# A change to a kernel

A Trainium2 kernel in raw Bass. Each change is traced through the code before it is run; then its result is given, and at the end why.

## The inputs

From the reference program:

~~~python
kernel_name = 'mk_decoder_postln_d2_seqx_r8_e2c3ec'
~~~

The reference program's inputs, by name, type and shape:

~~~text
x: float32 [8, 100, 128]
ctx_1024: float32 [8, 1444, 128]
L0_attn_in_proj_w: float32 [512, 128]
L0_attn_conv_w: float32 [256, 4]
L0_attn_conv_b: float32 [256]
L0_attn_x_proj_w: float32 [40, 256]
L0_attn_dt_proj_w: float32 [256, 8]
L0_attn_dt_proj_b: float32 [256]
L0_attn_A_log: float32 [256, 16]
L0_attn_D: float32 [256]
L0_attn_conv_wb: float32 [256, 4]
L0_attn_conv_bb: float32 [256]
L0_attn_x_proj_wb: float32 [40, 256]
L0_attn_dt_proj_wb: float32 [256, 8]
L0_attn_dt_proj_bb: float32 [256]
L0_attn_A_b_log: float32 [256, 16]
L0_attn_D_b: float32 [256]
L0_attn_out_proj_w: float32 [128, 256]
L0_xattn_Wq: float32 [128, 128]
L0_xattn_bq: float32 [128]
L0_xattn_Wk: float32 [128, 128]
L0_xattn_bk: float32 [128]
L0_xattn_Wv: float32 [128, 128]
L0_xattn_bv: float32 [128]
L0_xattn_Wo: float32 [128, 128]
L0_xattn_bo: float32 [128]
L0_ffn_w_freq_real: float32 [128, 128]
L0_ffn_w_freq_imag: float32 [128, 128]
L0_ffn_bias: float32 [128]
L1_attn_Wq: float32 [128, 128]
L1_attn_bq: float32 [128]
L1_attn_Wk: float32 [128, 32]
L1_attn_bk: float32 [32]
L1_attn_Wv: float32 [128, 32]
L1_attn_bv: float32 [32]
L1_attn_Wo: float32 [128, 128]
L1_attn_bo: float32 [128]
L1_xattn_Wq: float32 [128, 512]
L1_xattn_Wk: float32 [128, 512]
L1_xattn_Wv: float32 [128, 512]
L1_xattn_Wo: float32 [512, 128]
L1_xattn_bo: float32 [128]
L1_ffn_router_prob: float32 [4, 256, 4]
L1_ffn_norm_w: float32 [128]
L1_ffn_norm_b: float32 [128]
L1_ffn_q_w: float32 [128, 128]
L1_ffn_q_b: float32 [128]
L1_ffn_k_w: float32 [128, 128]
L1_ffn_k_b: float32 [128]
L1_ffn_v_w: float32 [128, 128]
L1_ffn_v_b: float32 [128]
L1_ffn_o_w: float32 [128, 128]
L1_ffn_o_b: float32 [128]
~~~

## The kernel

This version passes the check below. Parts that the changes do not touch are left out, as marked.

~~~python
from contextlib import ExitStack
import numpy as np
import concourse.bass as bass
from concourse import mybir
F32 = mybir.dt.float32
BF16 = mybir.dt.bfloat16
ALU = mybir.AluOpType
ACT = mybir.ActivationFunctionType
X_AXIS = mybir.AxisListType.X
D = 128
B, L = 8, 100
T = B * L
HT = T // 2
S = 1444
NST, DR, NC = 16, 8, 4
KT = 12
KC = [(0, 512), (512, 512), (1024, 420)]
# ... lines 18 to 24 left out
def build(nc, a):
    with ExitStack() as ctx:
        def sb(name, shape, dt=F32):
            return ctx.enter_context(nc.sbuf_tensor(name, shape, dt))
        def sem(name):
            return ctx.enter_context(nc.semaphore(name))
# ... lines 31 to 36 left out
        wts = {}
# ... lines 38 to 41 left out
        arena = sb("arena", [128, ARENA_W])
        PS = ctx.enter_context(nc.psum_tensor("ps", [128, 8, 512], F32))
        def carve(at):
            pos = [at]
# ... lines 46 to 56 left out
        ld = {g: sem("ld_" + g) for g in LOADS}
        z_ready, mean_ready, cent_ready, sq_ready = sem("z_ready"), sem("mean_ready"), sem("cent_ready"), sem("sq_ready")
        var_ready, ln_ready, rstd_ready, x_ready = sem("var_ready"), sem("ln_ready"), sem("rstd_ready"), sem("x_ready")
        op_done = sem("op_done")
        out_stored = sem("out_stored")
        ctx_ld = [sem("ctx_loaded0"), sem("ctx_loaded1")]
# ... lines 63 to 76 left out
        def act_ln(k):
# ... lines 78 to 80 left out
            for j in range(2):
                nc.scalar.wait_ge(var_ready, 2 * (k - 1) + j + 1)
                nc.scalar.activation(half(SQ, j), PS[:, 2 + j, 0:HT], ACT.Ln, bias=wts["eps"][:, 0:1]).then_inc(ln_ready, 1)
                nc.scalar.wait_ge(ln_ready, 2 * (k - 1) + j + 1)
                nc.scalar.activation(half(SQ, j), half(SQ, j), ACT.Exp, scale=-0.5).then_inc(rstd_ready, 1)
        def dve_residual(k, bias):
            for j in range(2):
                nc.vector.wait_ge(op_done, 2 * (k - 1) + j + 1)
                if bias is None:
                    ins = nc.vector.tensor_tensor(half(Z, j), PS[:, 4 + j, 0:HT], half(X[(k - 1) % 2], j), ALU.add)
                else:
                    ins = nc.vector.scalar_tensor_tensor(out=half(Z, j), in0=PS[:, 4 + j, 0:HT], scalar=bias,
# ... lines 93 to 124 left out
        inproj, xp_ready, pads, sz_ready = sem("inproj"), sem("xp_ready"), sem("pads_zero"), sem("sz_ready")
        tap0, conv_dve, u_ready = sem("tap0"), sem("conv_dve"), sem("u_ready")
        xproj, bc_hi, bc_r1, bc_mid, bc_ready, dtr_ready = sem("xproj"), sem("bc_hi"), sem("bc_r1"), sem("bc_mid"), sem("bc_ready"), sem("dtr_ready")
        dtproj, sp_act, relu_ready, dt_ready, dtu_ready = sem("dtproj"), sem("sp_act"), sem("relu_ready"), sem("dt_ready"), sem("dtu_ready")
        sel_ready, aexp, aneg, diag_ready = sem("sel_ready"), sem("aexp"), sem("aneg"), sem("diag_ready")
        dec_zeroed, b_copied = sem("dec_zeroed"), sem("b_copied")
        dec_ready, win_ready, scanned, g_ready = sem("dec_ready"), sem("win_ready"), sem("scanned"), sem("g_ready")
        b_ready, c_ready, y_added, yz_ready = sem("b_bcast"), sem("c_bcast"), sem("y_added"), sem("yz_ready")
        def pe_mamba():
# ... lines 134 to 164 left out
            def bcast(bank, which, d, done):
                for j in range(2):
                    m = nc.tensor.matmul(PS[:, bank + j, 0:HT], which, BC[d][:, j * HT:(j + 1) * HT], start=True, stop=True)
# ... lines 168 to 204 left out
        def tap(d, h, k):
            at = k if d == 0 else 2 * (NC - 1) - k
            return XP[h][:, :, at:at + L]
        def by_batch(v):
            return v.rearrange("p (b l) -> p b l", b=B)
        def act_mamba():
            nc.scalar.wait_ge(ld["mamba"], 16 * LOADS["mamba"])
            for h in range(2):
                nc.scalar.wait_ge(inproj, h + 1)
                nc.scalar.wait_ge(pads, 2)
                for j in range(2):
                    i = nc.scalar.activation(interior(h)[:, 4 * j:4 * j + 4, :], PS[:, 2 * h + j, 0:HT].rearrange("p (b l) -> p b l", b=4), ACT.Copy)
# ... lines 217 to 221 left out
            for d in range(2):
                for h in range(2):
                    nc.scalar.activation(by_batch(CACC[d][h]), tap(d, h, 0), ACT.Identity,
                                         bias=wts["conv_b"][:, 2 * d + h:2 * d + h + 1], scale=wts["conv_w"][:, 4 * (2 * d + h):4 * (2 * d + h) + 1]).then_inc(tap0, 1)
            nc.scalar.activation(SEL, wts["sel32"][:, :].unsqueeze(2).broadcast_to([128, 2 * NST, 128]), ACT.Copy).then_inc(sel_ready, 1)
# ... lines 227 to 232 left out
            for d in range(2):
                nc.scalar.wait_ge(xproj, d + 1)
                nc.scalar.activation(two(BC[d]), PS[:, 2 * d:2 * d + 2, 0:HT], ACT.Copy).then_inc(bc_hi, 1)
                nc.scalar.activation(two(DTR[d])[32:32 + DR], PS[32:32 + DR, 2 * d:2 * d + 2, 0:HT], ACT.Copy).then_inc(dtr_ready, 1)
            for d in range(2):
                for h in range(2):
# ... lines 239 to 241 left out
                    nc.scalar.activation(two(v), PS[:, 4 + 2 * h:6 + 2 * h, 0:HT], ACT.Abs, bias=wts["dt_b"][:, n:n + 1]).then_inc(sp_act, 1)
# ... lines 243 to 245 left out
                    nc.scalar.activation(v, v, ACT.Ln, bias=wts["one"][:, 0:1]).then_inc(sp_act, 1)
            nc.scalar.wait_ge(aneg, 1)
            def copy_b(m_, k):
# ... lines 249 to 251 left out
                nc.scalar.activation(two(BSB[k]), PS[:, 0:2, 0:HT], ACT.Copy).then_inc(b_copied, 1)
# ... lines 253 to 296 left out
                        if k > 1:
                            nc.vector.wait_ge(conv_dve, (NC - 1) * n + k - 1)
                        c = by_batch(CACC[d][h])
                        nc.vector.scalar_tensor_tensor(out=c, in0=tap(d, h, k), scalar=wts["conv_w"][:, 4 * n + k:4 * n + k + 1],
                                                       in1=c, op0=ALU.mult, op1=ALU.add).then_inc(conv_dve, 1)
            nc.vector.wait_ge(aexp, 1)
            nc.vector.tensor_scalar(ANEG, ANEG, -1.0, None, ALU.mult).then_inc(aneg, 1)
            for d in range(2):
                nc.vector.wait_ge(bc_hi, d + 1)
                nc.vector.wait_ge(dtr_ready, d + 1)
                if d == 1:
                    nc.vector.wait_ge(bc_ready, 1)
                nc.vector.tensor_tensor(two(R1)[64:128], PS[64:128, 2 * d:2 * d + 2, 0:HT], two(BC[d])[64:128], ALU.subtract).then_inc(bc_r1, 1)
                nc.vector.wait_ge(bc_r1, d + 1)
                nc.vector.tensor_copy(BC[d][64:128], R1[64:128]).then_inc(bc_mid, 1)
                nc.vector.wait_ge(bc_mid, d + 1)
                nc.vector.tensor_tensor(BC[d][96:128], R1[96:128], BC[d][96:128], ALU.subtract).then_inc(bc_ready, 1)
            for d in range(2):
                for h in range(2):
                    n = 2 * d + h
                    nc.vector.wait_ge(sp_act, 3 * n + 1)
                    nc.vector.tensor_scalar(two(DT[d][h]), PS[:, 4 + 2 * h:6 + 2 * h, 0:HT], wts["dt_b"][:, n:n + 1], 0.0, ALU.add, ALU.max).then_inc(relu_ready, 1)
                    nc.vector.wait_ge(sp_act, 3 * n + 3)
                    nc.vector.wait_ge(relu_ready, n + 1)
                    nc.vector.tensor_tensor(DT[d][h], DT[d][h], CACC[d][h], ALU.add).then_inc(dt_ready, 1)
                    nc.vector.wait_ge(dt_ready, n + 1)
                    nc.vector.tensor_tensor(DTU[d][h], DT[d][h], U[d][h], ALU.mult).then_inc(dtu_ready, 1)
            for d in range(2):
                with nc.vector.Fori(0, NST // 2) as pair:
                    for k in range(2):
                        m_ = pair * 2 + (k + d * NST)
                        for h in range(2):
                            nc.vector.wait_ge(dec_ready, 2 * m_ + h + 1)
                            nc.vector.wait_ge(win_ready, 2 * m_ + h + 1)
                            nc.vector.wait_ge(g_ready, 2 * m_ + h + 1)
                            if d == 0:
                                i = nc.vector.tensor_tensor_scan(H[h], DEC[d][h], WIN[k][h], 0.0, ALU.mult, ALU.add)
                            else:
                                i = nc.vector.tensor_tensor_scan(H[h][:, ::-1], DEC[d][h][:, ::-1], WIN[k][h][:, ::-1], 0.0, ALU.mult, ALU.add)
                            i.then_inc(scanned, 1)
                        nc.vector.wait_ge(c_ready, m_ + 1)
                        for h in range(2):
                            nc.vector.wait_ge(y_added, 2 * m_ + h + 1)
                            nc.vector.wait_ge(scanned, 2 * m_ + h + 5)
                            nc.vector.tensor_tensor(two(G[h]), two(H[h]), PS[:, 2:4, 0:HT], ALU.mult).then_inc(g_ready, 1)
            nc.vector.wait_ge(y_added, 2 + 4 * NST)
            nc.vector.wait_ge(sz_ready, 2)
            for h in range(2):
                nc.vector.tensor_tensor(two(YZ[h]), two(SZ[h]), PS[:, 4 + 2 * h:6 + 2 * h, 0:HT], ALU.mult).then_inc(yz_ready, 1)
            dve_residual(1, None)
        f32, b16 = carve(0)
        KST = [b16(8 * S).rearrange("p (g n) -> p g n", g=8) for _ in range(2)]
        VA = [f32(KT * 256).rearrange("p (t g n) -> p t g n", t=KT, g=8) for _ in range(2)]
        PT = [f32(16 * L) for _ in range(2)]
        K32, KR = f32(S), f32(S)
        KH = [b16(S) for _ in range(2)]
        KP = [None, b16(S), b16(S)]
        QM = [b16(16 * L) for _ in range(2)]
        QS = [b16(16 * L) for _ in range(2)]
        ONE_ROW = b16(S)
        Q32, QR = f32(T), f32(T)
        QP = [b16(T) for _ in range(3)]
        ACC0 = f32(4 * T).rearrange("p (i n) -> p i n", i=4)
        AS, RD = f32(HT), f32(HT)
        TILES = -(-16 * L // 128)
        TLAST = 16 * L - 128 * (TILES - 1)
        MX, MXC = f32(TILES * 3).rearrange("p (t c) -> p t c", c=3), f32(TILES)
        MB = b16(128)
        DH0 = 8.0 ** -0.5
        QDMA = 16 * 2 * len(TERMS)
        UNITS = 4 * KT
        MAXU = 3 * TILES
        JOBS = {2: dict(V0=(0, 0), V1=(1, 0), V2=(0, 1), K0=(1, 1), K1=(0, 2), K2=(1, 2), M=(0, 3), D=(1, 3)),
                1: dict(V0=(0, 0), V1=(1, 0), V2=(0, 1), M=(1, 1), D=(0, 2)),
                0: dict(D=(1, -2))}
        PRO = 5
        V_AT, K_AT, M_AT, MAX_KT = (0, 1, 2), (3, 4, 5), 10, 10
        q_mm, q_cut, q_hi, qp_st, qs_zero = sem("q_mm"), sem("q_cut"), sem("q_hi"), sem("q_parts_stored"), sem("stack_zero")
        qs_ld, mrow_ld = sem("qs_loaded"), sem("mrow_loaded")
        qm_ready, run_max, ones_ld = sem("qm_ready"), sem("run_max"), sem("ones_loaded")
# ... lines 377 to 383 stand in the diff
        den_mm, rd_ready, accn_ready = sem("den_mm"), sem("rd_ready"), sem("accn_ready")
# ... lines 385 to 390 stand in the diff
            return 1 if 4 * kt + g < MAXU and kt < MAX_KT else 0
        def steps(engine, body):
            with engine.Fori(0, B // 2 - 1) as pair:
                for u in range(2):
                    body(pair * 2 + u, u, 2)
            body(B - 2, 0, 1)
            body(B - 1, 1, 0)
        def waits(engine, *pairs):
            for _, n in pairs:
                if not isinstance(n, int):
                    engine.lower_val(n)
            for semaphore, n in pairs:
                engine.wait_ge(semaphore, n)
        def own_register(engine, value):
            if isinstance(value, int):
                return value
            r = engine.alloc_register(f"own_{nc.next_id()}")
            engine.reg_mov(r, value)
            return engine.snap(r)
        def loads_until(b, u, n):
            return (b - u) * (n // 2) + n
        def pe_k(c, u, bank, free):
            at, n = KC[c]
            nc.tensor.wait_ge(job_free[bank], free)
            nc.tensor.matmul(PS[:, 6 + bank, 0:n], wts["l0_wk"][:, :], CT[u][:, at:at + n], start=True, stop=True).then_inc(k_mm, 1)
        def pe_v(c, u, bank, free):
            nc.tensor.wait_ge(job_free[bank], free)
            for i in range(4):
                n = rows(4 * c + i)
                at = (4 * c + i) * 128
                m = nc.tensor.matmul(PS[0:n, 6 + bank, i * 128:i * 128 + 128], CT[u][:, at:at + n], wts["l0_wv"][:, :], start=True, stop=True)
            m.then_inc(v_mm, 1)
        def pe_max(unit, u, b):
            t, c = unit // 3, unit % 3
            at, n = KC[c]
            m = 128 if t < TILES - 1 else TLAST
            if unit < 3:
                nc.tensor.wait_ge(k_high, b * 3 + c + 1)
            if unit == 0:
                nc.tensor.wait_ge(qm_ready, b + 1)
            nc.tensor.wait_ge(mx_read, b * MAXU + unit + 1)
            nc.tensor.matmul(PS[0:m, 3 + unit % 2, 0:n], QM[u][:, t * 128:t * 128 + m], KH[u][:, at:at + n], start=True, stop=True).then_inc(mx_mm, 1)
        def pe_mt(b, bank, free):
            nc.tensor.wait_ge(mxc_ready, b + 1)
            nc.tensor.wait_ge(job_free[bank], free)
            nc.tensor.transpose(PS[0:TILES, 6 + bank, 0:128], MXC, wts["ident"][:, :]).then_inc(mt_mm, 1)
        def pe_xattn0():
            pe_x(1)
# ... lines 439 to 458 stand in the diff
                    nc.tensor.wait_ge(acc_free, b + 1)
                nc.tensor.wait_ge(exp_done, b * UNITS + (4 * kt + 4 + 3))
                for p in range(8):
                    r, j = p // 4, p % 4
                    m = nc.tensor.matmul(PS[32 * j:32 * j + 32, 5, 2 * L * r:2 * L * (r + 1)], VA[u][:, kt, p, :], PT[kt % 2][:, p * 2 * L:(p + 1) * 2 * L],
                                         start=(kt == 0 and r == 0), stop=(kt == KT - 1), skip_group_check=True)
                m.then_inc(pt_free, 1)
            def body(b, u, more):
                nxt = 0
                following = own_register(nc.tensor, b + 1)
                nc.tensor.wait_ge(qs_ld, b * QDMA + QDMA)
                nc.tensor.wait_ge(mrow_ld, b * 32 + 32)
                for kt in range(KT):
                    n = rows(kt)
                    if kt % 4 == 0:
                        nc.tensor.wait_ge(kst_ld[u][kt // 4], loads_until(b, u, 96))
                    for g in range(4):
                        unit = 4 * kt + g
                        nc.tensor.wait_ge(exp_done, b * UNITS + unit + 1)
                        for i in range(2):
                            p = 2 * g + i
                            m = nc.tensor.matmul(PS[0:n, unit % 3, i * 2 * L:(i + 1) * 2 * L], KST[u][0:97, p, kt * 128:kt * 128 + n], QS[u][0:97, p * 2 * L:(p + 1) * 2 * L],
                                                 start=(i == 0), stop=True, skip_group_check=True)
                        m.then_inc(unit_done, 1)
                        if more:
                            for _ in range(max_units(kt, g)):
                                pe_max(nxt, 1 - u, following)
                                nxt += 1
                    if kt > 0:
                        pv(b, u, kt - 1)
                    if more and kt in V_AT:
                        pe_v(V_AT.index(kt), 1 - u, *job(f"V{V_AT.index(kt)}", b, more))
                    if more == 2 and kt in K_AT:
                        if kt == K_AT[0]:
                            nc.tensor.wait_ge(ctx_ld[u], ctx_count(b, u) + 16)
                        pe_k(K_AT.index(kt), u, *job(f"K{K_AT.index(kt)}", b, more))
                    if more and kt == M_AT:
                        pe_mt(b + 1, *job("M", b, more))
                pv(b, u, KT - 1)
                bank, free = job("D", b, more)
                nc.tensor.wait_ge(acc_free, b + 2)
                nc.tensor.wait_ge(job_free[bank], free)
                nc.tensor.matmul(PS[:, 6 + bank, 0:HT], wts["seld"][:, :], AS, start=True, stop=True).then_inc(den_mm, 1)
            steps(nc.tensor, body)
            pe_out(ACC0, wts["l0_wo"], accn_ready, B + 1, 4)
        def ctx_count(b, u):
            return loads_until(b, u, 16)
        def pe_out(acc, w, ready, count, n):
            nc.tensor.wait_ge(ready, count)
            for j in range(2):
                for i in range(n):
                    m = nc.tensor.matmul(PS[:, 4 + j, 0:HT], w[:, i, :], acc[:, i, j * HT:(j + 1) * HT], start=(i == 0), stop=(i == n - 1))
                m.then_inc(op_done, 1)
        def act_kev(c, kb, u, bank, free):
            at, n = KC[c]
            nc.scalar.wait_ge(k_mm, kb * 3 + c + 1)
# ... lines 515 to 534 stand in the diff
                    nc.scalar.wait_ge(pt_free, b * KT + kt + 1)
                    for g in range(4):
                        unit = 4 * kt + g
                        nc.scalar.wait_ge(unit_done, b * UNITS + unit + 1)
                        nc.scalar.activation(PT[kt % 2][0:n, g * HT:(g + 1) * HT], PS[0:n, unit % 3, 0:HT], ACT.Exp).then_inc(exp_done, 1)
                    if more == 2 and kt in K_AT:
                        act_kev(K_AT.index(kt), b + 2, u, *job(f"K{K_AT.index(kt)}", b, more))
                    if more and kt == M_AT:
                        bank, free = job("M", b, more)
                        nc.scalar.wait_ge(mt_mm, b + 2)
                        nc.scalar.wait_ge(mrow_ld, b * 32 + 32)
                        nc.scalar.activation(MB[0:TILES, :], PS[0:TILES, 6 + bank, 0:128], ACT.Copy).then_inc(job_free[bank], 1)
                bank, free = job("D", b, more)
                nc.scalar.wait_ge(den_mm, b + 1)
                nc.scalar.wait_ge(accn_ready, b + 1)
                nc.scalar.activation(RD, PS[:, 6 + bank, 0:HT], ACT.Ln).then_inc(job_free[bank], 1)
                nc.scalar.wait_ge(job_free[bank], free + 1)
                nc.scalar.activation(RD, RD, ACT.Exp, scale=-1.0).then_inc(rd_ready, 1)
            steps(nc.scalar, body)
# ... lines 554 to 560 stand in the diff
                nc.gpsimd.wait_ge(k_cut, kb * 9 - 9 + 3 * c + 3)
            nc.gpsimd.tensor_tensor(KR[:, sl], K32[:, sl], KH[u][:, sl], ALU.subtract).then_inc(k_cut, 1)
            nc.gpsimd.tensor_tensor(KP[1][:, sl], K32[:, sl], KH[u][:, sl], ALU.subtract).then_inc(k_cut, 1)
            nc.gpsimd.wait_ge(k_cut, kb * 9 + 3 * c + 2)
            nc.gpsimd.tensor_tensor(KP[2][:, sl], KR[:, sl], KP[1][:, sl], ALU.subtract).then_inc(k_cut, 1)
        def pool_xattn0():
            def block_queries(b, u):
                nc.gpsimd.tensor_tensor(QM[u].rearrange("p (h n) -> p h n", h=16), QP[0][:, bass.ds(b * L, L)].unsqueeze(1).broadcast_to([128, 16, L]),
# ... lines 569 to 580 stand in the diff
                    block_queries(b + 2, u)
                    for c in range(3):
                        pool_kcut(c, b + 2, u, *job(f"K{c}", b, more))
                nc.gpsimd.wait_ge(rd_ready, b + 1)
                nc.gpsimd.tensor_tensor(ACC0[:, :, bass.ds(b * L, L)], AS.rearrange("p (i n) -> p i n", i=4), RD.rearrange("p (i n) -> p i n", i=4), ALU.mult).then_inc(accn_ready, 1)
            steps(nc.gpsimd, body)
        def dve_vev(c, u, b, bank):
            nc.vector.wait_ge(v_mm, b * 3 + c + 1)
            bias = wts["l0_bv"][:, :].rearrange("p (g n) -> p g n", g=8)
            last = c == 2
            for i in range(4):
                n = rows(4 * c + i)
                m = nc.vector.tensor_tensor(VA[u][0:n, 4 * c + i, :, 0:16], PS[0:n, 6 + bank, i * 128:i * 128 + 128].rearrange("p (g n) -> p g n", g=8), bias[0:n], ALU.add)
            m.then_inc(job_free[bank], 1)
        def dve_max(unit, b):
            t, c = unit // 3, unit % 3
            m = 128 if t < TILES - 1 else TLAST
            nc.vector.wait_ge(mx_mm, b * MAXU + unit + 1)
            nc.vector.tensor_reduce(MX[0:m, t, c:c + 1], PS[0:m, 3 + unit % 2, 0:KC[c][1]], X_AXIS, ALU.max).then_inc(mx_read, 1)
            if unit == MAXU - 1:
                nc.vector.wait_ge(mx_read, b * MAXU + MAXU + 2)
                if not isinstance(b, int) or b > 0:
                    nc.vector.wait_ge(mt_mm, b)
                nc.vector.tensor_reduce(MXC, MX, X_AXIS, ALU.max, negate=True).then_inc(mxc_ready, 1)
        def dve_xattn0():
            nc.vector.wait_ge(ld["l0x"], 16 * LOADS["l0x"])
            for j in range(2):
                nc.vector.wait_ge(q_mm, j + 1)
                nc.vector.tensor_scalar(half(Q32, j), PS[:, 4 + j, 0:HT], wts["l0_bq"][:, 0:1], DH0, ALU.add, ALU.mult).then_inc(q_cut, 1)
            nc.vector.wait_ge(q_hi, 2)
            nc.vector.wait_ge(q_cut, 2)
            nc.vector.tensor_tensor(QR, Q32, QP[0], ALU.subtract).then_inc(q_cut, 1)
            nc.vector.wait_ge(q_cut, 3)
            nc.vector.tensor_copy(QP[1], QR).then_inc(q_cut, 1)
            nc.vector.wait_ge(q_cut, 4)
            nc.vector.tensor_tensor(QP[2], QR, QP[1], ALU.subtract).then_inc(q_cut, 1)
            nc.vector.memset(ONE_ROW[0:1, :].bitcast(F32), TWO_ONES).then_inc(one_row, 1)
            nc.vector.memset(MX, 0.0).then_inc(va_init, 1)
            nc.vector.memset(QS[0][0:96, :].bitcast(F32), 0.0).then_inc(qs_zero, 1)
            nc.vector.memset(VA[0], 0.0).then_inc(va_init, 1)
            nc.vector.memset(QS[1][0:96, :].bitcast(F32), 0.0).then_inc(qs_zero, 1)
            nc.vector.wait_ge(va_init, 2)
            for unit in range(MAXU):
                dve_max(unit, 0)
            nc.vector.memset(VA[1], 0.0).then_inc(va_init, 1)
            nc.vector.wait_ge(va_init, 3)
            for u in range(2):
                nc.vector.memset(VA[u][:, 0:KT - 1, :, 16:17], 1.0).then_inc(va_init, 1)
# ... lines 629 to 635 stand in the diff
                    if more:
                        for g in range(4):
                            for _ in range(max_units(kt, g)):
                                dve_max(nxt, b + 1)
                                nxt += 1
                        if kt in V_AT:
                            dve_vev(V_AT.index(kt), 1 - u, b + 1, job(f"V{V_AT.index(kt)}", b, more)[0])
                nc.vector.wait_ge(pt_free, b * KT + (KT + 2))
                nc.vector.wait_ge(accn_ready, b + 1)
                nc.vector.tensor_copy(AS, PS[:, 5, 0:HT]).then_inc(acc_free, 1)
            steps(nc.vector, body)
            dve_residual(2, wts["l0_bo"][:, 0:1])
        def sp_queries(dst, done, b):
            for t, (pq, _) in enumerate(TERMS):
                for s in range(2):
                    r0 = 16 * t + 8 * s
                    nc.sync.dma_start(dst[r0:r0 + 8, :].rearrange("d (p s q) -> d p s q", p=8, s=2)[:, :, s, :],
                                      a["q_parts"][pq].rearrange("(p s d) n -> s d p n", s=2, d=8)[s][:, :, bass.ds(b * L, L)]).then_inc(done, 16)
        def sp_kstore(c, kb, u, after=()):
            at, n = KC[c]
            again = [(kst_ld[u][c], loads_until(kb, u, 96) - 96)] if not isinstance(kb, int) or kb > 1 else []
            waits(nc.sync, *after, (k_cut, kb * 9 + 3 * c + 3), *again)
            for i in range(3):
                nc.sync.dma_start(a["k_parts"][u, i, :, at:at + n], (KP[i] if i else KH[u])[:, at:at + n]).then_inc(kp_st[c], 16)
        def sp_kload(c, kb, u):
            at, n = KC[c]
            nc.sync.wait_ge(kp_st[c], kb * 48 + 48)
            for t, (_, pk) in enumerate(TERMS):
                nc.sync.dma_start(KST[u][16 * t:16 * t + 16, :, at:at + n],
                                  a["k_parts"][u, pk, :, at:at + n].rearrange("(p i) n -> i p n", i=16)).then_inc(kst_ld[u][c], 16)
        def sp_mrow(b, u, free):
            nc.sync.wait_ge(job_free[free[0]], free[1] + 1)
            nc.sync.dma_start(QS[u][96:97, 0:128 * (TILES - 1)], MB[0:TILES - 1, :]).then_inc(mrow_ld, 16)
            nc.sync.dma_start(QS[u][96:97, 128 * (TILES - 1):16 * L], MB[TILES - 1:TILES, 0:TLAST]).then_inc(mrow_ld, 16)
        def sp_ctx(b, u):
            nc.sync.dma_start(CT[u][:, :], a["ctx_t"][bass.ds(b, 1)].rearrange("b p n -> (b p) n")).then_inc(ctx_ld[u], 16)
        def sp_xattn0():
            nc.sync.wait_ge(x_ready, 2)
            nc.sync.wait_ge(one_row, 1)
            for u in range(2):
                nc.sync.dma_start(KST[u][96:97, :, :], ONE_ROW[0:1, :].unsqueeze(1).broadcast_to([1, 8, S])).then_inc(ones_ld, 16)
            nc.sync.wait_ge(q_cut, 5)
            for i in range(3):
                nc.sync.dma_start(a["q_parts"][i], QP[i]).then_inc(qp_st, 16)
            nc.sync.wait_ge(qp_st, 48)
            nc.sync.wait_ge(qs_zero, 2)
            sp_queries(QS[0], qs_ld, 0)
            for b in range(2):
                for c in range(3):
# ... lines 685 to 691 stand in the diff
                    if more == 2:
                        sp_ctx(b + 2, u)
                    sp_queries(QS[1 - u], qs_ld, b + 1)
                for c in range(2):
                    if more == 2:
                        sp_kstore(c, b + 2, u, [(unit_done, b * UNITS + 16 * (c + 1))])
                        sp_kload(c, b + 2, u)
                if more:
                    sp_mrow(b + 1, 1 - u, job("M", b, more))
                if more == 2:
                    sp_kstore(2, b + 2, u, [(unit_done, b * UNITS + UNITS)])
                    sp_kload(2, b + 2, u)
            steps(nc.sync, body)
        f32, _ = carve(STAGE5_HIGH + 6 * 1024)
        PT_F, QT_F, MIX = f32(128), f32(128), f32(128)
        ft_mm, ft_ev = sem("ft_mm"), sem("ft_ev")
        def pe_fourier_matrix():
            nc.tensor.wait_ge(ld["late"], 16 * LOADS["late"])
            w = wts
            nc.tensor.matmul(PS[:, 6, 0:128], w["ft_wr"][:, :], w["ft_c"][:, :], start=True, stop=False)
            nc.tensor.matmul(PS[:, 6, 0:128], w["ft_wi"][:, :], w["ft_s"][:, :], start=False, stop=True).then_inc(ft_mm, 1)
            nc.tensor.matmul(PS[:, 7, 0:128], w["ft_wi"][:, :], w["ft_c"][:, :], start=True, stop=False)
            nc.tensor.matmul(PS[:, 7, 0:128], w["ft_wr"][:, :], w["ft_ns"][:, :], start=False, stop=True).then_inc(ft_mm, 1)
            nc.tensor.wait_ge(ft_ev, 2)
            nc.tensor.matmul(PS[:, 6, 0:128], PT_F, w["ft_cd"][:, :], start=True, stop=False)
            nc.tensor.matmul(PS[:, 6, 0:128], QT_F, w["ft_nsd"][:, :], start=False, stop=True).then_inc(ft_mm, 1)
        def dve_fourier_matrix():
            for i, m in enumerate((PT_F, QT_F, MIX)):
                nc.vector.wait_ge(ft_mm, i + 1)
                nc.vector.tensor_copy(m, PS[:, 6 + i % 2, 0:128]).then_inc(ft_ev, 1)
        def pe_fourier():
            pe_x(2)
            nc.tensor.wait_ge(ft_ev, 3)
            for j in range(2):
                nc.tensor.matmul(PS[:, 4 + j, 0:HT], MIX, half(X[0], j), start=True, stop=True).then_inc(op_done, 1)
        SMALL_SEMS = {s: sem("small_" + s) for s in (
            "k_zero", "qk_mm", "v_mm", "q_ready", "k_ready", "va_zero", "va_one", "v_ready", "kb_loaded", "qb_loaded0", "qb_loaded1",
            "vb_loaded0", "vb_loaded1", "s_mm", "max_ready", "subtracted", "exp_done", "t_mm", "pt_ready", "pv_done", "as_ready",
            "den_mm", "ln_done", "rd_ready", "acc_ready")}
        class Small:
            def __init__(self, k, first, heads, scale, w, src, src_ready, src_count):
                self.k, self.heads, self.scale, self.R, self.w = k, heads, scale, heads // 8, w
                self.src, self.src_ready, self.src_count = src, src_ready, src_count
                f32, _ = carve(0)
                self.KB = f32(B * heads * L).rearrange("p (b n) -> p b n", b=B)
                self.KF, self.QF = f32(T), f32(T)
                self.VA = f32(B * 256).rearrange("p (b g n) -> p b g n", b=B, g=8)
                self.QB = [f32(L) for _ in range(2)]
                self.VB = [f32(256) for _ in range(2)]
                self.SS = [f32(8 * L) for _ in range(2)]
                self.PT = [f32(8 * L) for _ in range(2)]
                self.NM = [f32(8) for _ in range(2)]
                self.AS = [f32(2 * L) for _ in range(2)]
                self.RD = [f32(2 * L) for _ in range(2)]
                self.ACC = f32(2 * self.R * T).rearrange("p (i n) -> p i n", i=2 * self.R)
                self.end = f32
                self.s = SMALL_SEMS
                self.first = first
                self.arena_free = 2 * (k - 2)
            def before(self, name):
                once = dict(k_zero=1, qk_mm=2, v_mm=2, q_ready=1, k_ready=1, va_zero=1, va_one=1, v_ready=2)
                if self.first is None:
                    return 0
                if name in once:
                    return once[name]
                if name == "kb_loaded":
                    return 16 * self.first.heads
                return 16 * B // 2 if "loaded" in name else B * self.first.R
        def scores_view(v):
            return v.rearrange("p j (h n) -> p j h n", h=4)
        SMALL_CREDITS = dict(subtracted=2, t_mm=2, pt_ready=1, pv_done=2, as_ready=1, ln_done=1, acc_ready=2)
        def pe_small(q):
            s = q.s
            nc.tensor.wait_ge(q.src_ready, q.src_count)
            nc.tensor.wait_ge(ld["late"], 16 * LOADS["late"])
            for i, n in enumerate(("wq", "wk")):
                for j in range(2):
                    m = nc.tensor.matmul(PS[:, 2 * i + j, 0:HT], wts[q.w + n][:, :], half(q.src, j), start=True, stop=True)
                m.then_inc(s["qk_mm"], 1)
            for b in range(B):
                m = nc.tensor.matmul(PS[0:L, 4 + b // 4, b % 4 * 128:b % 4 * 128 + 128], q.src[:, b * L:(b + 1) * L], wts[q.w + "wv"][:, :], start=True, stop=True)
                if b % 4 == 3:
                    m.then_inc(s["v_mm"], 1)
# ... lines 775 to 787 left out
            def body(b, u, more):
                for r in range(q.R):
# ... lines 790 to 804 left out
                    for g in range(groups):
                        j, c = g % 4, g // 4
                        at = (4 * r + g) * 32
                        m = nc.tensor.matmul(PS[32 * j:32 * j + 32, 6, c * w:(c + 1) * w], q.VB[u][0:L, at:at + 32], q.PT[par][0:L, g * w:(g + 1) * w],
# ... lines 809 to 820 left out
        def dve_small(q):
# ... lines 822 to 827 left out
            bias = wts[q.w + "bv"][0:L, :].rearrange("p (g n) -> p g n", g=8)
            for c in range(2):
                nc.vector.wait_ge(s["v_mm"], q.before("v_mm") + c + 1)
                for b in range(4 * c, 4 * c + 4):
                    m = nc.vector.tensor_tensor(q.VA[0:L, b, :, 0:16], PS[0:L, 4 + c, b % 4 * 128:b % 4 * 128 + 128].rearrange("p (g n) -> p g n", g=8), bias, ALU.add)
# ... lines 833 to 853 left out
        def act_small(q):
            s = q.s
            nc.scalar.wait_ge(s["qk_mm"], q.before("qk_mm") + 2)
            nc.scalar.activation(two(q.KF), PS[:, 2:4, 0:HT], ACT.Identity, bias=wts[q.w + "bk"][:, 0:1]).then_inc(s["k_ready"], 1)
# ... lines 858 to 862 left out
            def body(b, u, more):
                for r in range(q.R):
# ... lines 865 to 867 left out
                    nc.scalar.activation(two(q.PT[par][0:L, :]), PS[0:L, 4:6, 0:HT], ACT.Copy).then_inc(s["pt_ready"], 1)
# ... lines 869 to 931 left out
        w5_ld, g_mm, g_ev, q5_mm, q5_ev = sem("w5_ld"), sem("g_mm"), sem("g_ev"), sem("q5_mm"), sem("q5_ev")
        c5_ld, cn_ld, qb5_ld = ([sem(f"{n}{u}") for u in range(2)] for n in ("c5_ld", "cn_ld", "qb5_ld"))
        ch_ready, qh_ready, mx5_mm, mx5_read, mxc5, mt5_mm, mb5, mrow5 = (sem(n) for n in ("ch_ready", "qh_ready", "mx5_mm", "mx5_read", "mxc5", "mt5_mm", "mb5", "mrow5"))
        unit5, exp5, pv5, ds5, den5, ln5, rd5, co5, init5, initp5 = (sem(n) for n in ("unit5", "exp5", "pv5", "ds5", "den5", "ln5", "rd5", "co5", "init5", "initp5"))
# ... lines 936 to 947 left out
        def pe_max5(unit, u, b):
            c, h = unit // 8, unit % 8
            at, n = KC[c]
# ... lines 951 to 954 left out
            nc.tensor.matmul(PS[0:L, 2 + unit % 2, 0:n], QH5[u][:, h * L:(h + 1) * L], CH[:, at:at + n], start=True, stop=True).then_inc(mx5_mm, 1)
# ... lines 956 to 1010 left out
        def act_xattn5():
            for n in range(16):
                h, j = n // 2, n % 2
                nc.scalar.wait_ge(q5_mm, n + 1)
                nc.scalar.activation(QPJ.rearrange("p (b h n) -> p b h n", b=B, h=8)[:, 4 * j:4 * j + 4, h, :],
                                     PS[:, n % 4, 0:HT].rearrange("p (b n) -> p b n", b=4), ACT.Copy, scale=64.0 ** -0.5).then_inc(q5_ev, 1)
            def turned(b):
# ... lines 1018 to 1020 left out
                nc.scalar.activation(MB5[0:8, :], PS[0:8, 6, 0:L], ACT.Copy).then_inc(mb5, 1)
# ... lines 1022 to 1113 left out
        xn_core, xn_ready, x_twice = sem("xn_core"), sem("xn_ready"), sem("x_twice")
# ... lines 1115 to 1147 left out
        def _(sp):
            for s, n in [(scanned, 4), (g_ready, 2), (exp_done, 3), (pt_free, 2), (acc_free, 1), (mx_read, 2), (accn_ready, 1), (job_free[0], 1), (job_free[1], 1),
                         (exp5, 2), (pv5, 2), (ds5, 2), (mx5_read, 2), (co5, 1), (ln5, 1), (den5, 1)]:
                sp.sem_inc(s, n)
            for s, n in SMALL_CREDITS.items():
                sp.sem_inc(SMALL_SEMS[s], n)
# ... lines 1154 to 1233 left out
W_RESIDENT = {
# ... lines 1235 to 1239 left out
    "l0_wq": ("l0x", (128, 128)), "l0_bq": ("l0x", (128, 1)), "l0_wk": ("l0x", (128, 128)), "l0_bk": ("l0x", (128, 1)),
# ... lines 1241 to 1252 left out
def layout(i):
# ... lines 1254 to 1306 left out
    o["l0_bq"], o["l0_bk"], o["l0_bo"] = col(X0("bq")), col(X0("bk")), col(X0("bo"))
# ... lines 1308 to 1347 left out
~~~

## The check

Each version is built for the chip and then run in the instruction-level simulator with its race detector on. The run must end, and the outputs must be finite and agree with the reference within bounds. A version can fail by a data race, a semaphore race, a deadlock, NaN or inf, wrong values, a read of memory that it has not written, or a refusal by the build. The simulator fills memory that was never written with NaN and refuses most reads of bytes that still belong to an earlier tile. The race detector takes semaphore waits and drains, with what follows from them, as order. Queue order serves between TensorE's matmuls and transposes, except in the row-tile case below; on another engine it does not order a compute instruction's write after an earlier compute instruction's read, whatever the distance. It also counts as data races, when nothing orders them, two engines on one PSUM bank and 32-partition quadrant, reads included; two matmuls from different row tiles of one tiling mode into one bank and quadrant; and two Pool instructions in which different Q7 cores both read or both write the same 16 partitions, the cores being counted from each operand's start partition. A wait on an engine's compute instruction covers its earlier compute instructions. Most reads of SBUF or PSUM bytes last written under another tensor's name are refused, padding included.

## Change 1, to the kernel above

~~~diff
--- before.py
+++ after.py
@@ -377,7 +377,7 @@
         kp_st = [sem(f"kp_stored{c}") for c in range(3)]
         kst_ld = [[sem(f"kst_loaded{u}_{c}") for c in range(3)] for u in range(2)]
         k_high, one_row = sem("k_high"), sem("one_row")
-        k_mm, k_full, k_cut, v_mm, va_init = sem("k_mm"), sem("k_full"), sem("k_cut"), sem("v_mm"), sem("va_init")
+        k_mm, k_cut, v_mm, va_init = sem("k_mm"), sem("k_cut"), sem("v_mm"), sem("va_init")
         job_free = [sem("job_free0"), sem("job_free1")]
         unit_done, exp_done, pt_free, acc_free = sem("unit_done"), sem("exp_done"), sem("pt_free"), sem("acc_free")
         mx_mm, mx_read, mxc_ready, mt_mm = sem("mx_mm"), sem("mx_read"), sem("mxc_ready"), sem("mt_mm")
@@ -385,6 +385,8 @@
         def job(name, b, more):
             bank, turn = JOBS[more][name]
             return bank, b * 4 + (PRO + 1 + turn)
+        def turn(n):
+            return n % 2, n // 2 + 1
         def rows(kt):
             return 128 if kt < KT - 1 else KLAST
         def max_units(kt, g):
@@ -439,20 +441,18 @@
             nc.tensor.wait_ge(ld["l0x"], 16 * LOADS["l0x"])
             for j in range(2):
                 nc.tensor.matmul(PS[:, 4 + j, 0:HT], wts["l0_wq"][:, :], half(X[1], j), start=True, stop=True).then_inc(q_mm, 1)
-            n = 0
-            for b in range(2):
-                nc.tensor.wait_ge(ctx_ld[b], 16)
-                for c in range(3):
-                    pe_k(c, b, n % 2, n // 2 + 1)
-                    n += 1
+            nc.tensor.wait_ge(ctx_ld[0], 16)
+            for c in range(3):
+                pe_k(c, 0, *turn(c))
             nc.tensor.wait_ge(q_cut, 2)
             for unit in range(MAXU):
                 pe_max(unit, 0, 0)
-            pe_mt(0, n % 2, n // 2 + 1)
-            n += 1
+            pe_mt(0, *turn(3))
             for c in range(3):
-                pe_v(c, 0, n % 2, n // 2 + 1)
-                n += 1
+                pe_v(c, 0, *turn(4 + c))
+            nc.tensor.wait_ge(ctx_ld[1], 16)
+            for c in range(3):
+                pe_k(c, 1, *turn(7 + c))
             nc.tensor.wait_ge(ones_ld, 32)
             def pv(b, u, kt):
                 if kt == 0:
@@ -515,20 +515,18 @@
             if not isinstance(kb, int) or kb > 0:
                 nc.scalar.wait_ge(kp_st[c], kb * 48)
                 nc.scalar.wait_ge(k_cut, kb * 9 - 9 + 3 * c + 3)
-            nc.scalar.activation(K32[:, at:at + n], PS[:, 6 + bank, 0:n], ACT.Identity, bias=wts["l0_bk"][:, 0:1]).then_inc(k_full, 1)
-            nc.scalar.activation(KH[u][:, at:at + n], PS[:, 6 + bank, 0:n], ACT.Identity, bias=wts["l0_bk"][:, 0:1]).then_inc(job_free[bank], 1)
-            nc.scalar.sem_inc(k_high, 1)
+            nc.scalar.activation(KH[u][:, at:at + n], PS[:, 6 + bank, 0:n], ACT.Identity, bias=wts["l0_bk"][:, 0:1]).then_inc(k_high, 1)
+            nc.scalar.activation(K32[:, at:at + n], PS[:, 6 + bank, 0:n], ACT.Identity, bias=wts["l0_bk"][:, 0:1]).then_inc(job_free[bank], 1)
         def act_xattn0():
             for j in range(2):
                 nc.scalar.wait_ge(q_cut, j + 1)
                 nc.scalar.activation(half(QP[0], j), half(Q32, j), ACT.Copy).then_inc(q_hi, 1)
-            n = 0
-            for b in range(2):
-                for c in range(3):
-                    act_kev(c, b, b, n % 2, 0)
-                    n += 1
+            for c in range(3):
+                act_kev(c, 0, 0, *turn(c))
             nc.scalar.wait_ge(mt_mm, 1)
-            nc.scalar.activation(MB[0:TILES, :], PS[0:TILES, 6, 0:128], ACT.Copy).then_inc(job_free[0], 1)
+            nc.scalar.activation(MB[0:TILES, :], PS[0:TILES, 7, 0:128], ACT.Copy).then_inc(job_free[1], 1)
+            for c in range(3):
+                act_kev(c, 1, 1, *turn(7 + c))
             def body(b, u, more):
                 for kt in range(KT):
                     n = rows(kt)
@@ -554,7 +552,7 @@
         def pool_kcut(c, kb, u, bank, free):
             at, n = KC[c]
             sl = slice(at, at + n)
-            nc.gpsimd.wait_ge(k_full, kb * 3 + c + 1)
+            nc.gpsimd.wait_ge(k_high, kb * 3 + c + 1)
             nc.gpsimd.wait_ge(job_free[bank], free + 1)
             if not isinstance(kb, int) or kb > 0:
                 nc.gpsimd.wait_ge(kp_st[c], kb * 48)
@@ -569,12 +567,11 @@
                                         wts["of_head"][:, :].unsqueeze(2).broadcast_to([128, 16, L]), ALU.mult).then_inc(qm_ready, 1)
             nc.gpsimd.wait_ge(q_hi, 2)
             block_queries(0, 0)
-            n = 0
-            for b in range(2):
-                for c in range(3):
-                    pool_kcut(c, b, b, n % 2, n // 2 + 1)
-                    n += 1
+            for c in range(3):
+                pool_kcut(c, 0, 0, *turn(c))
             block_queries(1, 1)
+            for c in range(3):
+                pool_kcut(c, 1, 1, *turn(7 + c))
             def body(b, u, more):
                 if more == 2:
                     nc.gpsimd.wait_ge(mx_mm, b * MAXU + MAXU)
@@ -629,7 +626,7 @@
                 nc.vector.memset(VA[u][0:KLAST, KT - 1, :, 16:17], 1.0).then_inc(va_init, 1)
             nc.vector.wait_ge(va_init, 7)
             for c in range(3):
-                dve_vev(c, 0, 0, (7 + c) % 2)
+                dve_vev(c, 0, 0, turn(4 + c)[0])
             def body(b, u, more):
                 nxt = 0
                 for kt in range(KT):
@@ -685,7 +682,7 @@
                     sp_kstore(c, b, b)
                     sp_kload(c, b, b)
                 if b == 0:
-                    sp_mrow(0, 0, (0, 4))
+                    sp_mrow(0, 0, turn(3))
             def body(b, u, more):
                 if more:
                     nc.sync.wait_ge(unit_done, b * UNITS + 1)
~~~

### Trace

1. Hunks in order.
   - The semaphore list drops `k_full`.
   - `turn(n)` is added and returns `(n % 2, n // 2 + 1)`, meaning bank and free count.
   - PE prologue: context 0 K (jobs 0-2), maxima, transpose (job 3), V (jobs 4-6), then context 1 K (jobs 7-9). It touches PSUM banks 6/7, `job_free` and `ctx_ld[1]`.
   - `act_kev`: KH is evicted first and increments `k_high`. K32 is second and increments `job_free[bank]`. The `sem_inc` is gone.
   - ACT prologue: three evictions, the MB copy from bank 7 with `job_free[1]`, then three evictions.
   - `pool_kcut` waits `k_high` in place of `k_full`.
   - Pool prologue: `block_queries(1, 1)` moves before batch 1's cuts.
   - DVE prologue: V banks become `turn(4 + c)[0]`.
   - SP: `sp_mrow(0, 0, turn(3))`.

2. Names and arguments. `job` has a local `turn` that shadows the function only inside `job`, which does not call it. `*turn(c)` fills the `bank, free` of `pe_k`, `act_kev`, `pe_v`, `pe_mt` and `pool_kcut`. `sp_mrow` takes the tuple and uses `free[0]` and `free[1]`. The removed counter `n` is not read by `pv`, and `body` sets its own. Both printed uses of `k_full` are edited; the left-out lines are not decided on. The build meets no new operand type.

3. Bank accounting. SP's credits set `job_free[0]` and `job_free[1]` to 1.
   - Job 0: bank 0, waits 1, releases to 2.
   - Job 1: bank 1, waits 1, releases to 2.
   - Job 2: bank 0, waits 2, releases to 3.
   - Job 3 (transpose): bank 1, waits 2, releases to 3.
   - Job 4 (V0): bank 0, waits 3, releases to 4.
   - Job 5 (V1): bank 1, waits 3, releases to 4.
   - Job 6 (V2): bank 0, waits 4, releases to 5.
   - Job 7: bank 1, waits 4, releases to 5.
   - Job 8: bank 0, waits 5, releases to 6.
   - Job 9: bank 1, waits 5, releases to 6.

   The steady loop starts with `job("V0", 0, 2)` = (0, 0 + 5 + 1 + 0) = (0, 6) and V1 = (1, 6). Both banks stand at 6, so the hand-over agrees with PRO.

4. Do the consumers use the same banks? ACT's MB copy reads `PS[0:TILES, 7, 0:128]` and increments `job_free[1]`; `turn(3)` is (1, 2), bank 7. DVE reads banks `turn(4..6)[0]` = 0, 1, 0, matching `pe_v`. ACT evictions use `turn(7 + c)` = 1, 0, 1, matching `pe_k`. SP waits `job_free[1] >= 3`, exactly the MB copy's release. TILES is 13, so the transpose writes 13 partitions and the copy reads 13.

5. Could different increments meet one `job_free` wait? ACT and DVE both increment. On bank 0, job 4's DVE release follows `v_mm`, whose matmuls waited for `>= 3`; job 6's follows `>= 4`; job 8's ACT release follows `k_mm` after `>= 5`. On bank 1, job 5 waits for 3 and job 7 for 4. Every next producer is gated on the previous release, so the increments form a chain.

6. Swapped eviction. Is the bank released while KH still reads it? KH is issued first and K32 increments `job_free[bank]`; a wait on an engine's compute instruction covers its earlier compute instructions. PE therefore writes the bank only after both reads, and no PE write meets an ACT read in one bank and quadrant, the collision that the Trainium skill's PSUM page describes.
   For `pe_max`, the data needed is KH, and `.then_inc(k_high, 1)` now hangs on KH's own write. Batch 0 units 0, 1, 2 wait 1, 2, 3. Batch 1 waits 4, 5, 6.

7. Does Pool read K32 too early? `k_high` says only that KH is written. The next line, `nc.gpsimd.wait_ge(job_free[bank], free + 1)`, must stand for K32. Prologue values are 2, 2, 3 for jobs 0-2, each being that job's K32 release. For jobs 7-9 they are 5, 6, 6, again the K32 releases. In the loop, K0 at b=0 is (1, 7): Pool waits 8, the release by K32 of that job. At b=5, K0 free is 20 + 5 + 1 + 1 = 27, wait 28. K32 is covered by that wait alone.

8. Overwrites in `act_kev(c, 1, 1)`. K32 chunk c was read by Pool in batch 0's cuts. The wait is `k_cut >= 3c + 3`, after all three cuts of that chunk. `kp_st[c] >= 48` covers the stores. KH[1] has no earlier reader in this stage. For kb=2, KH[0] was read by `pe_max` of batch 0, and ACT waits `k_mm >= 7`, a PE matmul issued after those; MATMULs complete in order. KH[0]'s stores are covered by `kp_st[c] >= 96`. Pool's KP and KR rewriting keeps its waits.

9. Is there a cycle? PE's transpose needs `mxc_ready`, DVE's prologue maxima. These need QM[0] (Pool, first in queue after `q_hi`), KH[0] (ACT's first three evictions) and `mx_read`. ACT waits `mt_mm >= 1`, then copies. SP stores and loads batch 0 on `k_cut` 3, 6, 9, which Pool gives without batch 1, then waits `job_free[1] >= 3`.
   ACT's batch 1 evictions need `k_mm` 4-6. PE gives these after V releases from DVE, whose remaining waits are `va_init` and `v_mm`. `kp_st[c] >= 48` comes from stores ahead of `sp_mrow`. Pool batch 1 waits `k_high` 4-6, and SP batch 1 stores wait `k_cut` 12, 15, 18. No arrow goes back.
   The first issue of CT[1] stands in left-out lines. The wait for it only moves later on PE, so its load gains no new obstacle from the printed code.

10. Later context reads. `pe_k(c, 1, ...)` follows `ctx_ld[1] >= 16`, and body 0's `pe_v` on CT[1] follows as well. `sp_ctx(2, 0)` waits `unit_done >= 1`; that matmul is after all reads of CT[0] on PE. CT[1] is refilled in body 1 after `unit_done` 49, later than its K and V jobs.

11. `block_queries(1, 1)` moved up. It reads QP[0] columns 100-199, complete by `q_hi >= 2`, and writes QM[1]. Earlier tenants of those arena bytes are not printed. `q_hi` hangs on `q_cut`, then `q_mm`, then the normalised X[1], after the previous stage's output projection. QM[0] is written under the same order. `qm_ready` reaches 2 earlier, which only helps `pe_max` unit 0 of batch 1. The next rewrite of QM[0] waits `mx_mm >= MAXU`.

12. Does `pv` see VA[0]? V2 is released to `job_free[0]` = 5, and PE job 8 waits 5 in the prologue, before any `pv`. V1 is released to `job_free[1]` = 4, and job 7 waits that. The ones columns precede `dve_vev` on DVE and are covered by the same increments.

13. MB and MXC reuse. ACT's next MB write waits `mrow_ld >= 32`, after both row DMAs. DVE's next MXC write waits `mt_mm >= 1`. Neither count moved with the reordering.

14. Weighing. No fault was found in banks, counts, order or progress. The riskiest new access is Pool's read of K32 after `k_full` disappears; `nc.gpsimd.wait_ge(job_free[bank], free + 1)` closes it, since K32's activation now carries that increment. The remaining doubt is with arena tenants and left-out lines. The forecast is a pass.

Verdict before the run: it passes the check (chance of passing: 92 in 100).

### Result

The version passed the check.

## Why change 1 passed

A near version failed with a data race:

~~~text
RaceCondition: Single-core race (core 0)
READ(arena) without proper synchronization with prior op WRITE(arena) which is Activation instruction #140, but this READ is only synchronized with Activation instructions through #138.
Prior Instruction I-6162 : ACT Activation out=[dt.bfloat16@arena_set+48080:[[79200, 128], [1, 512]]] in=[dt.float32@ps_set+3584:[[4096, 128], [1, 512]], dt.float32@w_l0_bk_set:[[1, 128], [1, 1]], 1, 0] func=ActivationFunctionType.Identity  update:S[job_free1]++1
[cut]
~~~

From that version to this one:

~~~diff
--- before.py
+++ after.py
@@ -378,5 +378,5 @@
         kst_ld = [[sem(f"kst_loaded{u}_{c}") for c in range(3)] for u in range(2)]
         k_high, one_row = sem("k_high"), sem("one_row")
-        k_mm, k_full, k_cut, v_mm, va_init = sem("k_mm"), sem("k_full"), sem("k_cut"), sem("v_mm"), sem("va_init")
+        k_mm, k_cut, v_mm, va_init = sem("k_mm"), sem("k_cut"), sem("v_mm"), sem("va_init")
         job_free = [sem("job_free0"), sem("job_free1")]
         unit_done, exp_done, pt_free, acc_free = sem("unit_done"), sem("exp_done"), sem("pt_free"), sem("acc_free")
@@ -516,7 +516,6 @@
                 nc.scalar.wait_ge(kp_st[c], kb * 48)
                 nc.scalar.wait_ge(k_cut, kb * 9 - 9 + 3 * c + 3)
-            nc.scalar.activation(K32[:, at:at + n], PS[:, 6 + bank, 0:n], ACT.Identity, bias=wts["l0_bk"][:, 0:1]).then_inc(k_full, 1)
-            nc.scalar.activation(KH[u][:, at:at + n], PS[:, 6 + bank, 0:n], ACT.Identity, bias=wts["l0_bk"][:, 0:1]).then_inc(job_free[bank], 1)
-            nc.scalar.sem_inc(k_high, 1)
+            nc.scalar.activation(KH[u][:, at:at + n], PS[:, 6 + bank, 0:n], ACT.Identity, bias=wts["l0_bk"][:, 0:1]).then_inc(k_high, 1)
+            nc.scalar.activation(K32[:, at:at + n], PS[:, 6 + bank, 0:n], ACT.Identity, bias=wts["l0_bk"][:, 0:1]).then_inc(job_free[bank], 1)
         def act_xattn0():
             for j in range(2):
@@ -554,5 +553,5 @@
             at, n = KC[c]
             sl = slice(at, at + n)
-            nc.gpsimd.wait_ge(k_full, kb * 3 + c + 1)
+            nc.gpsimd.wait_ge(k_high, kb * 3 + c + 1)
             nc.gpsimd.wait_ge(job_free[bank], free + 1)
             if not isinstance(kb, int) or kb > 0:
~~~

The easiest break was `pe_max` reading KH just after ACT writes it. The new PE prologue starts the maxima after only three K jobs. The line that keeps it right is the KH activation carrying `.then_inc(k_high, 1)` itself.

The near version kept `nc.scalar.sem_inc(k_high, 1)` behind the KH activation. The Trainium skill's PSUM page says that an increment on a sequencer instruction can fire while the engine instruction is in flight.

Its message names a bf16 write to the arena, 512 wide, from PS offset 3584 (7 × 512, so bank 7), updating `job_free1`. Summing the printed carve sizes puts KH[0] at bf16 element 47568, and 47568 + 512 = 48080, so this is chunk 1 of KH[0]. The reader is likely `pe_max` unit 1: PE had waited `job_free[0] >= 2` for job 2, covering chunk 0 (likely #138), but nothing for job 1's release.

The kernel before the change also had the `sem_inc`. There context 1's `pe_k` jobs came before the maxima and waited `job_free[1] >= 2`, `job_free[0] >= 3` and `job_free[1] >= 3`, which covered all three KH chunks.

The swap leaves K32 last. Pool's `nc.gpsimd.wait_ge(job_free[bank], free + 1)` covers it, and PE reuses the bank only after both reads.

The trace in hindsight. The forecast was right. Step 6 decided it: "`.then_inc(k_high, 1)` now hangs on KH's own write". It did not say why the removed `sem_inc` would be unsafe under the new PE order. Step 14 ranked Pool's K32 read as riskiest, while the near version's failure was on KH; step 7 does close K32 correctly.

Bank counts, waits of 8 and 28, and TILES = 13 recount correctly.

Steps 2, 9 and 11 left points open on left-out lines: other uses of `k_full`, the first load of CT[1], and earlier arena tenants of QM[1]. The pass settles these for the simulator. A chip run of either version is not run.

To carry over. When a reordering moves a reader closer to its producer, check that the semaphore it waits on is incremented by the producing engine instruction, not by a trailing `sem_inc` whose gap some intervening wait used to cover.
